# Startup reordering across queues and engines, and tighter interleaving of transposes, splits and FFN products in the group loop

A Trainium2 kernel in raw Bass, reviewed for correctness before it was run.

## The reference

~~~python
import numpy as np
import jax
import jax.numpy as jnp
def _softmax(x, axis=-1):
    return jax.nn.softmax(x, axis=axis)
def _gelu(x):
    return jax.nn.gelu(x, approximate=True)
def _silu(x):
    return jax.nn.silu(x)
def _sigmoid(x):
    return jax.nn.sigmoid(x)
def _layernorm(x, axis=-1, eps=1e-05):
    m = jnp.mean(x, axis=axis, keepdims=True)
    v = jnp.var(x, axis=axis, keepdims=True)
    return (x - m) / jnp.sqrt(v + eps)
def _scatter_add(tgt, idx, src, axis=0):
    return tgt.at[idx].add(src)
def _segment_sum(src, seg, n):
    return jax.ops.segment_sum(src, seg, n)
kernel_name = 'mk_adaln_ffn_d1_seqx_r8_5aa765'
def setup_inputs(seed: int=0):
    np.random.seed(seed)
    _w = jnp.asarray
    def _rec_inputs():
        import jax
        import jax.numpy as jnp
        _rk = jax.random.key(seed)
        x = -0.000125 + 0.9999 * jax.random.normal(jax.random.fold_in(_rk, 1), (128, 32, 512), jnp.float32)
        _lenS = 32 - jax.random.randint(jax.random.fold_in(_rk, 7), (128,), 0, max(1, 32 // 4) + 1, jnp.int32)
        _lenS2 = 32 - jax.random.randint(jax.random.fold_in(_rk, 8), (128,), 0, max(1, 32 // 4) + 1, jnp.int32)
        cond_128 = 0.0061147 + 1.02565 * jax.random.normal(jax.random.fold_in(_rk, 11), (128, 128), jnp.float32)
        fside_S_0 = -0.022604 + 0.987366 * jax.random.normal(jax.random.fold_in(_rk, 12), (32,), jnp.float32)
        return (x, cond_128, fside_S_0)
    x, cond_128, fside_S_0 = _rec_inputs()
    def _L0_cond_setup():
        import jax, jax.numpy as jnp
        import numpy as np
        from jax import lax
        N, C_IN, L = (32, 32, 512)
        C_OUT, K, GROUPS = (32, 9, 4)
        C_DIM, PAD, STRIDE = (128, 4, 1)
        key = jax.random.key(seed)
        k1, k2, k3, k4, k5 = jax.random.split(key, 5)
        x = jax.random.normal(k1, (N, C_IN, L), dtype=jnp.float32)
        c = jax.random.normal(k2, (N, C_DIM), dtype=jnp.float32)
        weight = jax.random.normal(k3, (C_OUT, C_IN // GROUPS, K), dtype=jnp.float32)
        c_weight = jax.random.normal(k4, (C_OUT, C_DIM), dtype=jnp.float32)
        bias = jax.random.normal(k5, (C_OUT,), dtype=jnp.float32)
        return {'x': x, 'c': c, 'weight': weight, 'c_weight': c_weight, 'bias': bias}
    _L0_cond_all = _L0_cond_setup()
    _L0_cond_in = {k: v for k, v in _L0_cond_all.items() if k in ('weight', 'c_weight')}
    del _L0_cond_all
    def _L0_ffn_setup():
        import jax, jax.numpy as jnp
        import numpy as np
        B_, S, D_IN, D_OUT = (4, 256, 512, 512)
        N, RANK, ALPHA = (8, 16, 32)
        SCALE = ALPHA / RANK
        key = jax.random.key(seed)
        kx, ka, kb, kw, kbias = jax.random.split(key, 5)
        x = jax.random.normal(kx, (B_, S, D_IN), dtype=jnp.float32)
        lora_A = jax.random.normal(ka, (N, RANK, D_IN), dtype=jnp.float32) * (1.0 / np.sqrt(D_IN))
        lora_B = jax.random.normal(kb, (N, D_OUT, RANK), dtype=jnp.float32) * (1.0 / np.sqrt(RANK))
        W = jax.random.normal(kw, (D_OUT, D_IN), dtype=jnp.float32) * (1.0 / np.sqrt(D_IN))
        bias = jax.random.normal(kbias, (D_OUT,), dtype=jnp.float32) * 0.01
        lora_weights = jnp.full((N,), 1.0 / N, dtype=jnp.float32)
        return {'x': x, 'lora_A': lora_A, 'lora_B': lora_B, 'W': W, 'bias': bias, 'lora_weights': lora_weights}
    _L0_ffn_all = _L0_ffn_setup()
    _L0_ffn_in = {k: v for k, v in _L0_ffn_all.items() if k in ('lora_A', 'lora_B', 'W', 'bias', 'lora_weights')}
    del _L0_ffn_all
    return {'x': x, 'cond_128': cond_128, 'fside_S_0': fside_S_0, 'L0_cond_weight': _L0_cond_in['weight'], 'L0_cond_c_weight': _L0_cond_in['c_weight'], 'L0_ffn_lora_A': _L0_ffn_in['lora_A'], 'L0_ffn_lora_B': _L0_ffn_in['lora_B'], 'L0_ffn_W': _L0_ffn_in['W'], 'L0_ffn_bias': _L0_ffn_in['bias'], 'L0_ffn_lora_weights': _L0_ffn_in['lora_weights']}
def reference(x, cond_128, fside_S_0, L0_cond_weight, L0_cond_c_weight, L0_ffn_lora_A, L0_ffn_lora_B, L0_ffn_W, L0_ffn_bias, L0_ffn_lora_weights):
    import jax
    import jax.numpy as jnp
    def _L0_cond_ref(x, c, weight, c_weight, bias):
        import jax, jax.numpy as jnp
        import numpy as np
        from jax import lax
        N, C_IN, L = (32, 32, 512)
        C_OUT, K, GROUPS = (32, 9, 4)
        C_DIM, PAD, STRIDE = (128, 4, 1)
        out = lax.conv_general_dilated(x, weight, window_strides=(STRIDE,), padding=[(PAD, PAD)], dimension_numbers=('NCH', 'OIH', 'NCH'), feature_group_count=GROUPS)
        ctx = jnp.einsum('nd,od->no', c, c_weight)
        out = out + ctx[:, :, None] + bias[None, :, None]
        return out
    def _L0_ffn_ref(x, lora_A, lora_B, W, bias, lora_weights):
        import jax, jax.numpy as jnp
        import numpy as np
        B_, S, D_IN, D_OUT = (4, 256, 512, 512)
        N, RANK, ALPHA = (8, 16, 32)
        SCALE = ALPHA / RANK
        h = jnp.einsum('bsd,nrd->nbsr', x, lora_A)
        coef = (SCALE * lora_weights)[:, None, None]
        lora_out = jnp.einsum('nbsr,nor->bso', h, lora_B * coef)
        base = jnp.einsum('bsd,od->bso', x, W) + bias
        return base + lora_out
    x = x + _L0_ffn_ref(_L0_cond_ref(x, cond_128, L0_cond_weight, L0_cond_c_weight, fside_S_0), L0_ffn_lora_A, L0_ffn_lora_B, L0_ffn_W, L0_ffn_bias, L0_ffn_lora_weights)
    return x
_drawn_inputs = setup_inputs
def setup_inputs(seed=0):
    import zlib
    import numpy as np
    out = dict(_drawn_inputs(seed))
    spreads = {'L0_ffn_lora_weights': (0.125, 0.2)}
    factors = {'L0_ffn_bias': 64.0}
    for name, (base, spread) in spreads.items():
        noise = np.random.default_rng([zlib.crc32(name.encode()), seed]).standard_normal(out[name].shape)
        drawn = base * np.exp(spread * noise) if base else spread * noise
        out[name] = jnp.asarray(drawn.astype(out[name].dtype))
    for name, factor in factors.items():
        out[name] = (out[name] * factor).astype(out[name].dtype)
    return out
~~~

## The kernel before

This version passed the check below.

~~~python
from contextlib import ExitStack
import concourse.bass as bass
from concourse import mybir
ALU = mybir.AluOpType
ACT = mybir.ActivationFunctionType
F32 = mybir.dt.float32
F32R = mybir.dt.float32r
P = 128
def adaln_ffn(
    nc: bass.Bass,
    x: bass.AP,
    cond: bass.AP,
    chan_bias: bass.AP,
    conv_w: bass.AP,
    ctx_w: bass.AP,
    lora_a: bass.AP,
    lora_b: bass.AP,
    ffn_w: bass.AP,
    ffn_bias: bass.AP,
    lora_weights: bass.AP,
    out: bass.AP,
):
    N, C, L = x.shape
    OUT_CH, CG, TAPS = conv_w.shape
    GROUPS = C // CG
    NL, RANK, _ = lora_a.shape
    M = ffn_w.shape[0]
    LORA_SCALE = 32.0 / RANK
    S = P // CG
    PAD = TAPS // 2
    J = S + TAPS - 1
    CHUNK = 512 // CG
    Q = L // CHUNK
    TPC = CHUNK // S
    EDGE = PAD * CG
    KT = L // P
    MT = M // P
    RING = 4
    TOEP_SP = 10
    assert N == P and OUT_CH == C and NL * RANK == P and Q == CG and Q % RING == 0 and M == 512
    with ExitStack() as ctx:
        def sb(name, shape, dt=F32):
            return ctx.enter_context(nc.sbuf_tensor(name, shape, dt))
        def ps(name, shape):
            return ctx.enter_context(nc.psum_tensor(name, shape, F32))
        def sem(name):
            return ctx.enter_context(nc.semaphore(name))
        ident = sb("ident", [P, P])
        xres = sb("xres", [P, C, L])
        xtile = sb("xtile", [P, RING, TPC, S * CG])
        xt = sb("xt", [P, Q, TPC * P])
        conv = sb("conv", [P, CG, L])
        ct_hi = sb("ct_hi", [P, CG, KT * P], F32R)
        ct_lo = sb("ct_lo", [P, CG, KT * P], F32R)
        wt_hi = sb("wt_hi", [P, KT, M], F32R)
        wt_lo = sb("wt_lo", [P, KT, M], F32R)
        toep_rev = sb("toep_rev", [P, GROUPS, CG, J])
        toep = sb("toep", [P, GROUPS, J, CG])
        toep_first = sb("toep_first", [P, GROUPS, J - 2 * PAD, CG])
        toep_wrap = sb("toep_wrap", [P, GROUPS, 2 * PAD, CG])
        w_nat = sb("w_nat", [P, MT, L])
        a_nat = sb("a_nat", [P, L])
        b_nat = sb("b_nat", [P, NL, MT, RANK])
        b_col = sb("b_col", [P, MT, NL * RANK])
        bt = sb("bt", [P, M])
        lw_rows = sb("lw_rows", [P, NL])
        cond_nat = sb("cond_nat", [P, P])
        ctxw_nat = sb("ctxw_nat", [C, P])
        cond_t = sb("cond_t", [P, P + C])
        chan_bias_rows = sb("chan_bias_rows", [P, C])
        row_bias = sb("row_bias", [P, C])
        ffn_bias_rows = sb("ffn_bias_rows", [P, M])
        ps_xt = ps("ps_xt", [P, 2, 512])
        ps_conv = ps("ps_conv", [P, 2, 512])
        ps_ct = ps("ps_ct", [P, 2, 512])
        ps_y = ps("ps_y", [P, 2, 512])
        x0_in = [sem(f"x0_in{i}") for i in range(4)]
        x_in = sem("x_in")
        toep_zero = sem("toep_zero")
        toep_in = sem("toep_in")
        toep_in_pool = sem("toep_in_pool")
        w_in = sem("w_in")
        a_in = sem("a_in")
        b_in = sem("b_in")
        lw_in = sem("lw_in")
        cond_in = sem("cond_in")
        chan_bias_in = sem("chan_bias_in")
        ffn_bias_in = sem("ffn_bias_in")
        ident_zero = sem("ident_zero")
        ident_ready = sem("ident_ready")
        toep_copied = sem("toep_copied")
        toep_ready = sem("toep_ready")
        cond_t_ps = sem("cond_t_ps")
        cond_t_ready = sem("cond_t_ready")
        ctx_ps = sem("ctx_ps")
        row_bias_ready = sem("row_bias_ready")
        b_col_ready = sem("b_col_ready")
        bt_ps = sem("bt_ps")
        bt_ready = sem("bt_ready")
        wt_ps = sem("wt_ps")
        wt_hi_ready = sem("wt_hi_ready")
        wt_lo_ready = sem("wt_lo_ready")
        xres_ready = sem("xres_ready")
        xtile_ready = sem("xtile_ready")
        xt_ps = sem("xt_ps")
        xt_ready = sem("xt_ready")
        conv_ps = sem("conv_ps")
        conv_ready = sem("conv_ready")
        ct_ps = sem("ct_ps")
        ct_hi_ready = sem("ct_hi_ready")
        ct_lo_ready = sem("ct_lo_ready")
        y_ps = sem("y_ps")
        y_ready = sem("y_ready")
        out_done = sem("out_done")
        def nth(g, i):
            return CG * g + i
        def wait_for(eng, s, count):
            if not isinstance(count, int) or count > 0:
                eng.wait_ge(s, count)
        def load_toeplitz(eng, s, arrived):
            eng.dma_start(toep_rev[s * CG:(s + 1) * CG, :, :, S - 1 - s:S - 1 - s + TAPS]
                          .rearrange("c g o k -> c (g o) k"),
                          conv_w.rearrange("o c k -> c o k")).then_inc(arrived, 16)
        def x_part(g, lo, hi):
            part = xres[:, bass.ds(nth(g, 0), CG), lo:hi]
            return part.rearrange("p c (t s) -> p t c s", s=min(S, hi - lo))
        def tile_part(q, t0, t1, s0, s1):
            return xtile[:, q % RING, t0:t1, :].rearrange("p t (s c) -> p t c s", c=CG)[:, :, :, s0:s1]
        block = ctx.enter_context(nc.Block())
        @block.sync
        def _(sp):
            def load_quarter(i):
                part = slice(i * L // 4, (i + 1) * L // 4)
                sp.dma_start(xres[:, 0:CG, part], x[:, 0:CG, part]).then_inc(x0_in[i], 16)
            load_quarter(0)
            load_quarter(3)
            sp.dma_start(w_nat[:], ffn_w.rearrange("(p t) l -> p t l", t=MT)).then_inc(w_in, 16)
            sp.wait_ge(toep_zero, 1)
            for s in range(TOEP_SP):
                load_toeplitz(sp, s, toep_in)
            sp.dma_start(a_nat[:], lora_a.rearrange("i r l -> (i r) l")).then_inc(a_in, 16)
            load_quarter(1)
            load_quarter(2)
            sp.dma_start(ffn_bias_rows[:], ffn_bias.rearrange("(a m) -> a m", a=1).to_broadcast([P, M])
                         ).then_inc(ffn_bias_in, 16)
            for g in range(1, GROUPS):
                if g > 1:
                    sp.wait_ge(x_in, 16 * (g - 1))
                sp.dma_start(xres[:, g * CG:(g + 1) * CG, :], x[:, g * CG:(g + 1) * CG, :]).then_inc(x_in, 16)
            def store_pair(g, o):
                sp.wait_ge(y_ready, nth(g, o + 2))
                sp.dma_start(out[:, bass.ds(nth(g, o), 2), :],
                             xres[:, bass.ds(nth(g, o), 2), :]).then_inc(out_done, 16)
            with sp.Fori(0, GROUPS) as g:
                for o in range(0, CG, 2):
                    store_pair(g, o)
            sp.wait_ge(out_done, 16 * C // 2)
        @block.gpsimd
        def _(pool):
            nc.gpsimd.memset(toep_rev[:], 0.0).then_inc(toep_zero, 1)
            nc.gpsimd.memset(ident[:], 0.0).then_inc(ident_zero, 1)
            pool.wait_ge(ident_zero, 1)
            nc.gpsimd.affine_select(out=ident[:], in_=ident[:], compare_op=ALU.not_equal, fill=1.0, base=0,
                                    pattern=[[-1, P]], channel_multiplier=1).then_inc(ident_ready, 1)
            for s in range(TOEP_SP, S):
                load_toeplitz(pool, s, toep_in_pool)
            pool.wait_ge(ffn_bias_in, 16)
            PIECE = CG // 4
            def add_bias(g, i):
                part = xres[:, bass.ds(nth(g, PIECE * i), PIECE), :]
                nc.gpsimd.tensor_tensor(part, part, ffn_bias_rows[:].unsqueeze(1).to_broadcast([P, PIECE, M]),
                                        ALU.add).then_inc(xres_ready, 1)
            pool.wait_ge(xtile_ready, Q)
            for i in range(4):
                add_bias(0, i)
            with pool.Fori(1, GROUPS) as g:
                pool.wait_ge(xtile_ready, nth(g, Q))
                for i in reversed(range(4)):
                    add_bias(g, i)
        @block.scalar
        def _(act):
            act.dma_start(b_nat[:], lora_b.rearrange("i (p t) r -> p i t r", t=MT)).then_inc(b_in, 16)
            act.dma_start(lw_rows[:], lora_weights.rearrange("(a i) -> a i", a=1).to_broadcast([P, NL])
                          ).then_inc(lw_in, 16)
            act.dma_start(cond_nat[:], cond).then_inc(cond_in, 16)
            act.dma_start(ctxw_nat[:], ctx_w).then_inc(cond_in, 16)
            act.dma_start(chan_bias_rows[:], chan_bias.rearrange("(a m) -> a m", a=1).to_broadcast([P, C])
                          ).then_inc(chan_bias_in, 16)
            def order_x(g, q):
                n = nth(g, q)
                wait_for(act, xt_ps, n - RING + 1)
                if q == 0:
                    nc.scalar.copy(tile_part(0, 0, 1, 0, PAD), x_part(g, L - PAD, L))
                    nc.scalar.copy(tile_part(0, 0, 1, PAD, S), x_part(g, 0, S - PAD))
                    last = nc.scalar.copy(tile_part(0, 1, TPC, 0, S), x_part(g, S - PAD, CHUNK - PAD))
                else:
                    last = nc.scalar.copy(tile_part(q, 0, TPC, 0, S), x_part(g, q * CHUNK - PAD, (q + 1) * CHUNK - PAD))
                last.then_inc(xtile_ready, 1)
            def xt_out(g, q):
                act.wait_ge(xt_ps, nth(g, q + 1))
                nc.scalar.copy(xt[:, q, :], ps_xt[:, q % 2, :]).then_inc(xt_ready, 1)
            def c_hi(g, o):
                act.wait_ge(ct_ps, nth(g, o + 1))
                nc.scalar.copy(ct_hi[:, o, :], ps_ct[:, o % 2, :]).then_inc(ct_hi_ready, 1)
            act.wait_ge(x0_in[0], 16)
            act.wait_ge(x0_in[3], 16)
            order_x(0, 0)
            order_x(0, 1)
            xt_out(0, 0)
            xt_out(0, 1)
            act.wait_ge(cond_t_ps, 2)
            nc.scalar.copy(cond_t[:], ps_ct[:, 0, 0:P + C]).then_inc(cond_t_ready, 1)
            act.wait_ge(x0_in[1], 16)
            order_x(0, 2)
            order_x(0, 3)
            xt_out(0, 2)
            for lt in range(KT):
                act.wait_ge(wt_ps, lt + 1)
                nc.scalar.copy(wt_hi[:, lt, :], ps_y[:, lt % 2, :].rearrange("l (t p) -> l p t", t=MT)
                               ).then_inc(wt_hi_ready, 1)
            for q in range(4, Q):
                if q == 4:
                    act.wait_ge(x0_in[2], 16)
                order_x(0, q)
                xt_out(0, q - 1)
            xt_out(0, Q - 1)
            for o in range(CG // 2):
                c_hi(0, o)
            with act.Fori(1, GROUPS) as g:
                act.wait_ge(x_in, 16 * g)
                order_x(g, 0)
                order_x(g, 1)
                xt_out(g, 0)
                c_hi(g - 1, 4)
                c_hi(g - 1, 5)
                order_x(g, 2)
                xt_out(g, 1)
                c_hi(g - 1, 6)
                c_hi(g - 1, 7)
                for q in range(2, Q - 1):
                    order_x(g, q + 1)
                    xt_out(g, q)
                xt_out(g, Q - 1)
                for o in range(CG // 2):
                    c_hi(g, o)
            for o in range(CG // 2, CG):
                c_hi(GROUPS - 1, o)
        @block.vector
        def _(dve):
            def c_lo(g, o):
                dve.wait_ge(ct_hi_ready, nth(g, o + 1))
                nc.vector.tensor_tensor(ct_lo[:, o, :], ps_ct[:, o % 2, :],
                                        ct_hi[:, o, :].bitcast(F32), ALU.subtract).then_inc(ct_lo_ready, 1)
            def conv_out(g, q):
                dve.wait_ge(conv_ps, nth(g, q + 1))
                if q == 0:
                    wait_for(dve, ct_ps, nth(g, 0))
                nc.vector.tensor_tensor(
                    conv[:, :, q * CHUNK:(q + 1) * CHUNK],
                    ps_conv[:, q % 2, :].rearrange("p (l o) -> p o l", o=CG),
                    row_bias[:, bass.ds(g * CG, CG)].unsqueeze(2).to_broadcast([P, CG, CHUNK]),
                    ALU.add).then_inc(conv_ready, 1)
            def y_out(g, o):
                dve.wait_ge(y_ps, nth(g, o + 1))
                if o == 0:
                    dve.wait_ge(xres_ready, 4 * g + 4)
                row = xres[:, bass.ds(nth(g, o), 1), :].rearrange("p a m -> p (a m)")
                nc.vector.tensor_tensor(row, ps_y[:, o % 2, :], row, ALU.add).then_inc(y_ready, 1)
            nc.vector.memset(toep_wrap[:], 0.0).then_inc(toep_copied, 1)
            dve.wait_ge(b_in, 16)
            dve.wait_ge(lw_in, 16)
            for t in range(MT):
                nc.vector.tensor_tensor(b_col[:, t, :].rearrange("p (i r) -> p i r", i=NL), b_nat[:, :, t, :],
                                        lw_rows[:].unsqueeze(2).to_broadcast([P, NL, RANK]), ALU.mult
                                        ).then_inc(b_col_ready, 1)
            dve.wait_ge(ctx_ps, 1)
            dve.wait_ge(chan_bias_in, 16)
            nc.vector.tensor_tensor(row_bias[:], ps_ct[:, 1, 0:C], chan_bias_rows[:], ALU.add
                                    ).then_inc(row_bias_ready, 1)
            dve.wait_ge(bt_ps, 1)
            nc.vector.tensor_scalar(bt[:], ps_ct[:, 0, :], LORA_SCALE, None, ALU.mult).then_inc(bt_ready, 1)
            for lt in range(KT):
                dve.wait_ge(wt_hi_ready, lt + 1)
                nc.vector.tensor_tensor(wt_lo[:, lt, :], ps_y[:, lt % 2, :].rearrange("l (t p) -> l p t", t=MT),
                                        wt_hi[:, lt, :].bitcast(F32), ALU.subtract).then_inc(wt_lo_ready, 1)
            dve.wait_ge(toep_in, 16 * TOEP_SP)
            dve.wait_ge(toep_in_pool, 16 * (S - TOEP_SP))
            for g in range(GROUPS):
                nc.vector.tensor_copy(toep[:, g, :, :], toep_rev[:, g, :, ::-1].rearrange("p o j -> p j o")
                                      ).then_inc(toep_copied, 1)
            dve.wait_ge(toep_copied, GROUPS + 1)
            nc.vector.tensor_copy(toep_first[:], toep[:, :, 2 * PAD:J, :]).then_inc(toep_copied, 1)
            nc.vector.tensor_copy(toep_wrap[0:EDGE], toep[0:EDGE, :, 0:2 * PAD, :]).then_inc(toep_ready, 1)
            dve.wait_ge(toep_copied, GROUPS + 2)
            nc.vector.memset(toep_first[0:EDGE], 0.0).then_inc(toep_ready, 1)
            dve.wait_ge(row_bias_ready, 1)
            for q in range(Q):
                conv_out(0, q)
            for o in range(CG // 2):
                c_lo(0, o)
            with dve.Fori(1, GROUPS) as g:
                y_out(g - 1, 0)
                c_lo(g - 1, 4)
                c_lo(g - 1, 5)
                y_out(g - 1, 1)
                c_lo(g - 1, 6)
                c_lo(g - 1, 7)
                y_out(g - 1, 2)
                conv_out(g, 0)
                y_out(g - 1, 3)
                conv_out(g, 1)
                conv_out(g, 2)
                y_out(g - 1, 4)
                conv_out(g, 3)
                conv_out(g, 4)
                y_out(g - 1, 5)
                conv_out(g, 5)
                conv_out(g, 6)
                conv_out(g, 7)
                y_out(g - 1, 6)
                c_lo(g, 0)
                c_lo(g, 1)
                y_out(g - 1, 7)
                c_lo(g, 2)
                c_lo(g, 3)
            last = GROUPS - 1
            y_out(last, 0)
            c_lo(last, 4)
            c_lo(last, 5)
            y_out(last, 1)
            c_lo(last, 6)
            c_lo(last, 7)
            for o in range(2, CG):
                y_out(last, o)
        @block.tensor
        def _(pe):
            def transpose_x(g, q):
                n = nth(g, q)
                pe.wait_ge(xtile_ready, n + 1)
                wait_for(pe, xt_ready, n - 1)
                for t in range(TPC):
                    mm = nc.tensor.transpose(ps_xt[:, q % 2, t * P:(t + 1) * P], xtile[:, q % RING, t, :], ident[:])
                mm.then_inc(xt_ps, 1)
            def convolve(g, q):
                n = nth(g, q)
                pe.wait_ge(xt_ready, nth(g, min(q + 2, Q)))
                wait_for(pe, conv_ready, n - 1)
                def product(slot, tile, matrix, lo, hi, start=False):
                    return nc.tensor.matmul(ps_conv[:, q % 2, lo * CG:hi * CG], xt[:, slot, tile * P:(tile + 1) * P],
                                            matrix.rearrange("p a j o -> p (a j o)"),
                                            start=start, stop=False, skip_group_check=True)
                here = bass.ds(g, 1)
                if q == 0:
                    product(q, 0, toep_first[:, here, :, :], 0, J - 2 * PAD, start=True)
                else:
                    product(q, 0, toep[:, here, 2 * PAD:J, :], 0, J - 2 * PAD, start=True)
                for t in range(1, TPC):
                    product(q, t, toep[:, here, :, :], t * S - 2 * PAD, t * S - 2 * PAD + J)
                if q < Q - 1:
                    mm = product(q + 1, 0, toep[:, here, 0:2 * PAD, :], CHUNK - 2 * PAD, CHUNK)
                else:
                    mm = product(0, 0, toep_wrap[:, here, :, :], CHUNK - 2 * PAD, CHUNK)
                mm.then_inc(conv_ps, 1)
            def transpose_conv(g, o):
                n = nth(g, o)
                wait_for(pe, ct_lo_ready, n - 1)
                for lt in range(KT):
                    if o == 0 and lt == 0:
                        pe.wait_ge(conv_ready, nth(g, Q - Q // KT))
                    if o == 0 and lt == KT - 1:
                        pe.wait_ge(conv_ready, nth(g, Q))
                    mm = nc.tensor.transpose(ps_ct[:, o % 2, lt * P:(lt + 1) * P],
                                             conv[:, o, lt * P:(lt + 1) * P], ident[:])
                mm.then_inc(ct_ps, 1)
            def ffn(g, o):
                n = nth(g, o)
                if o < 2:
                    pe.wait_ge(ct_lo_ready, nth(g, 2 * o + 2))
                else:
                    pe.wait_ge(ct_lo_ready, n + 1)
                    pe.wait_ge(y_ready, n - 1)
                for lt in range(KT):
                    for ct, wt in ((ct_hi, wt_hi), (ct_hi, wt_lo), (ct_lo, wt_hi)):
                        mm = nc.tensor.matmul(ps_y[:, o % 2, :], ct[:, o, lt * P:(lt + 1) * P], wt[:, lt, :],
                                              start=(lt == 0 and ct is ct_hi and wt is wt_hi),
                                              stop=(lt == KT - 1 and ct is ct_lo))
                mm.then_inc(y_ps, 1)
            pe.wait_ge(ident_ready, 1)
            transpose_x(0, 0)
            transpose_x(0, 1)
            pe.wait_ge(cond_in, 32)
            nc.tensor.transpose(ps_ct[:, 0, 0:P], cond_nat[:], ident[:]).then_inc(cond_t_ps, 1)
            nc.tensor.transpose(ps_ct[:, 0, P:P + C], ctxw_nat[:], ident[0:C, 0:C]).then_inc(cond_t_ps, 1)
            pe.wait_ge(cond_t_ready, 1)
            nc.tensor.matmul(ps_ct[:, 1, 0:C], cond_t[:, 0:P], cond_t[:, P:P + C], start=True, stop=True
                             ).then_inc(ctx_ps, 1)
            transpose_x(0, 2)
            pe.wait_ge(b_col_ready, MT)
            for t in range(MT):
                mm = nc.tensor.transpose(ps_ct[:, 0, t * P:(t + 1) * P], b_col[:, t, :], ident[:])
            mm.then_inc(bt_ps, 1)
            pe.wait_ge(w_in, 16)
            pe.wait_ge(a_in, 16)
            pe.wait_ge(bt_ready, 1)
            for lt in range(KT):
                wait_for(pe, wt_lo_ready, lt - 1)
                for t in range(MT):
                    nc.tensor.matmul(ps_y[:, lt % 2, t * P:(t + 1) * P], w_nat[:, t, lt * P:(lt + 1) * P], ident[:],
                                     start=(t == 0), stop=False, skip_group_check=True)
                nc.tensor.matmul(ps_y[:, lt % 2, :], a_nat[:, lt * P:(lt + 1) * P], bt[:],
                                 start=False, stop=True, skip_group_check=True).then_inc(wt_ps, 1)
            pe.wait_ge(toep_ready, 2)
            for q in range(3, Q):
                convolve(0, q - 3)
                transpose_x(0, q)
            for q in range(Q - 3, Q):
                convolve(0, q)
            for o in range(CG // 2):
                transpose_conv(0, o)
            pe.wait_ge(wt_lo_ready, KT)
            with pe.Fori(1, GROUPS) as g:
                ffn(g - 1, 0)
                transpose_x(g, 0)
                transpose_conv(g - 1, 4)
                transpose_conv(g - 1, 5)
                ffn(g - 1, 1)
                transpose_x(g, 1)
                transpose_conv(g - 1, 6)
                transpose_conv(g - 1, 7)
                ffn(g - 1, 2)
                transpose_x(g, 2)
                convolve(g, 0)
                transpose_x(g, 3)
                ffn(g - 1, 3)
                convolve(g, 1)
                transpose_x(g, 4)
                convolve(g, 2)
                ffn(g - 1, 4)
                transpose_x(g, 5)
                convolve(g, 3)
                transpose_x(g, 6)
                convolve(g, 4)
                ffn(g - 1, 5)
                transpose_x(g, 7)
                convolve(g, 5)
                convolve(g, 6)
                convolve(g, 7)
                ffn(g - 1, 6)
                transpose_conv(g, 0)
                transpose_conv(g, 1)
                ffn(g - 1, 7)
                transpose_conv(g, 2)
                transpose_conv(g, 3)
            last = GROUPS - 1
            ffn(last, 0)
            transpose_conv(last, 4)
            transpose_conv(last, 5)
            ffn(last, 1)
            transpose_conv(last, 6)
            transpose_conv(last, 7)
            for o in range(2, CG):
                ffn(last, o)
_INS = ['x', 'cond_128', 'fside_S_0', 'L0_cond_weight', 'L0_cond_c_weight', 'L0_ffn_lora_A', 'L0_ffn_lora_B',
        'L0_ffn_W', 'L0_ffn_bias', 'L0_ffn_lora_weights']
_OUTS = [((128, 32, 512), 'float32')]
def kernel(**inputs):
    import numpy as _np
    import concourse.bacc as _bacc
    from concourse import mybir as _mybir
    from concourse.bass_utils import run_bass_kernel_spmd as _run
    nc = _bacc.Bacc("TRN2", target_bir_lowering=False, num_devices=1)
    arrays, args = {}, []
    for name in _INS:
        a = _np.ascontiguousarray(inputs[name])
        arrays[f"in_{name}_dram"] = a
        args.append(nc.dram_tensor(f"in_{name}_dram", a.shape, _mybir.dt.from_np(a.dtype), kind="ExternalInput").ap())
    for i, (shape, dtype) in enumerate(_OUTS):
        dt = _mybir.dt.from_np(_np.dtype(dtype))
        args.append(nc.dram_tensor(f"out_{i}_dram", shape, dt, kind="ExternalOutput").ap())
    adaln_ffn(nc, *args)
    r = _run(nc, [arrays], core_ids=[0])
    got = tuple(r.results[0][f"out_{i}_dram"] for i in range(len(_OUTS)))
    return got[0]
~~~

## The change

The change shortens startup. The first two input chunks are put in order on the Vector engine, the conditioning loads move to the SP queue between the others, and the merged-weight products, the context product and the first convolutions are interleaved, with the Vector-side split of the weights moved into helpers. In the steady loop only two conv transposes are done ahead of a group, so each FFN product follows its own hi/lo split instead of waiting for a batch of them. The last pair of output channels is stored as two single-channel DMAs so that the tail drains sooner.

~~~diff
--- before.py
+++ after.py
@@ -125,37 +125,56 @@
             part = xres[:, bass.ds(nth(g, 0), CG), lo:hi]
             return part.rearrange("p c (t s) -> p t c s", s=min(S, hi - lo))
         def tile_part(q, t0, t1, s0, s1):
             return xtile[:, q % RING, t0:t1, :].rearrange("p t (s c) -> p t c s", c=CG)[:, :, :, s0:s1]
+        def order_x(eng, copy, g, q):
+            wait_for(eng, xt_ps, nth(g, q - RING + 1))
+            if q == 0:
+                copy(tile_part(0, 0, 1, 0, PAD), x_part(g, L - PAD, L))
+                copy(tile_part(0, 0, 1, PAD, S), x_part(g, 0, S - PAD))
+                last = copy(tile_part(0, 1, TPC, 0, S), x_part(g, S - PAD, CHUNK - PAD))
+            else:
+                last = copy(tile_part(q, 0, TPC, 0, S), x_part(g, q * CHUNK - PAD, (q + 1) * CHUNK - PAD))
+            last.then_inc(xtile_ready, 1)
         block = ctx.enter_context(nc.Block())
         @block.sync
         def _(sp):
             def load_quarter(i):
                 part = slice(i * L // 4, (i + 1) * L // 4)
                 sp.dma_start(xres[:, 0:CG, part], x[:, 0:CG, part]).then_inc(x0_in[i], 16)
             load_quarter(0)
             load_quarter(3)
+            sp.wait_ge(toep_zero, 1)
+            for s in range(TOEP_SP // 2):
+                load_toeplitz(sp, s, toep_in)
             sp.dma_start(w_nat[:], ffn_w.rearrange("(p t) l -> p t l", t=MT)).then_inc(w_in, 16)
-            sp.wait_ge(toep_zero, 1)
-            for s in range(TOEP_SP):
+            sp.dma_start(a_nat[:], lora_a.rearrange("i r l -> (i r) l")).then_inc(a_in, 16)
+            for s in range(TOEP_SP // 2, TOEP_SP):
                 load_toeplitz(sp, s, toep_in)
-            sp.dma_start(a_nat[:], lora_a.rearrange("i r l -> (i r) l")).then_inc(a_in, 16)
             load_quarter(1)
+            sp.dma_start(cond_nat[:], cond).then_inc(cond_in, 16)
+            sp.dma_start(ctxw_nat[:], ctx_w).then_inc(cond_in, 16)
+            sp.dma_start(chan_bias_rows[:], chan_bias.rearrange("(a m) -> a m", a=1).to_broadcast([P, C])
+                         ).then_inc(chan_bias_in, 16)
             load_quarter(2)
             sp.dma_start(ffn_bias_rows[:], ffn_bias.rearrange("(a m) -> a m", a=1).to_broadcast([P, M])
                          ).then_inc(ffn_bias_in, 16)
             for g in range(1, GROUPS):
                 if g > 1:
                     sp.wait_ge(x_in, 16 * (g - 1))
                 sp.dma_start(xres[:, g * CG:(g + 1) * CG, :], x[:, g * CG:(g + 1) * CG, :]).then_inc(x_in, 16)
-            def store_pair(g, o):
-                sp.wait_ge(y_ready, nth(g, o + 2))
-                sp.dma_start(out[:, bass.ds(nth(g, o), 2), :],
-                             xres[:, bass.ds(nth(g, o), 2), :]).then_inc(out_done, 16)
-            with sp.Fori(0, GROUPS) as g:
+            def store(g, o, channels):
+                sp.wait_ge(y_ready, nth(g, o + channels))
+                sp.dma_start(out[:, bass.ds(nth(g, o), channels), :],
+                             xres[:, bass.ds(nth(g, o), channels), :]).then_inc(out_done, 16)
+            with sp.Fori(0, GROUPS - 1) as g:
                 for o in range(0, CG, 2):
-                    store_pair(g, o)
-            sp.wait_ge(out_done, 16 * C // 2)
+                    store(g, o, 2)
+            for o in range(0, CG - 2, 2):
+                store(GROUPS - 1, o, 2)
+            store(GROUPS - 1, CG - 2, 1)
+            store(GROUPS - 1, CG - 1, 1)
+            sp.wait_ge(out_done, 16 * (C // 2 + 1))
         @block.gpsimd
         def _(pool):
             nc.gpsimd.memset(toep_rev[:], 0.0).then_inc(toep_zero, 1)
             nc.gpsimd.memset(ident[:], 0.0).then_inc(ident_zero, 1)
@@ -181,70 +200,59 @@
         def _(act):
             act.dma_start(b_nat[:], lora_b.rearrange("i (p t) r -> p i t r", t=MT)).then_inc(b_in, 16)
             act.dma_start(lw_rows[:], lora_weights.rearrange("(a i) -> a i", a=1).to_broadcast([P, NL])
                           ).then_inc(lw_in, 16)
-            act.dma_start(cond_nat[:], cond).then_inc(cond_in, 16)
-            act.dma_start(ctxw_nat[:], ctx_w).then_inc(cond_in, 16)
-            act.dma_start(chan_bias_rows[:], chan_bias.rearrange("(a m) -> a m", a=1).to_broadcast([P, C])
-                          ).then_inc(chan_bias_in, 16)
-            def order_x(g, q):
-                n = nth(g, q)
-                wait_for(act, xt_ps, n - RING + 1)
-                if q == 0:
-                    nc.scalar.copy(tile_part(0, 0, 1, 0, PAD), x_part(g, L - PAD, L))
-                    nc.scalar.copy(tile_part(0, 0, 1, PAD, S), x_part(g, 0, S - PAD))
-                    last = nc.scalar.copy(tile_part(0, 1, TPC, 0, S), x_part(g, S - PAD, CHUNK - PAD))
-                else:
-                    last = nc.scalar.copy(tile_part(q, 0, TPC, 0, S), x_part(g, q * CHUNK - PAD, (q + 1) * CHUNK - PAD))
-                last.then_inc(xtile_ready, 1)
             def xt_out(g, q):
                 act.wait_ge(xt_ps, nth(g, q + 1))
                 nc.scalar.copy(xt[:, q, :], ps_xt[:, q % 2, :]).then_inc(xt_ready, 1)
             def c_hi(g, o):
                 act.wait_ge(ct_ps, nth(g, o + 1))
                 nc.scalar.copy(ct_hi[:, o, :], ps_ct[:, o % 2, :]).then_inc(ct_hi_ready, 1)
-            act.wait_ge(x0_in[0], 16)
-            act.wait_ge(x0_in[3], 16)
-            order_x(0, 0)
-            order_x(0, 1)
-            xt_out(0, 0)
-            xt_out(0, 1)
-            act.wait_ge(cond_t_ps, 2)
-            nc.scalar.copy(cond_t[:], ps_ct[:, 0, 0:P + C]).then_inc(cond_t_ready, 1)
-            act.wait_ge(x0_in[1], 16)
-            order_x(0, 2)
-            order_x(0, 3)
-            xt_out(0, 2)
-            for lt in range(KT):
+            def w_hi(lt):
                 act.wait_ge(wt_ps, lt + 1)
                 nc.scalar.copy(wt_hi[:, lt, :], ps_y[:, lt % 2, :].rearrange("l (t p) -> l p t", t=MT)
                                ).then_inc(wt_hi_ready, 1)
+            xt_out(0, 0)
+            xt_out(0, 1)
+            act.wait_ge(x0_in[1], 16)
+            order_x(act, nc.scalar.copy, 0, 2)
+            w_hi(0)
+            order_x(act, nc.scalar.copy, 0, 3)
+            w_hi(1)
+            act.wait_ge(cond_t_ps, 2)
+            nc.scalar.copy(cond_t[:], ps_ct[:, 0, 0:P + C]).then_inc(cond_t_ready, 1)
+            xt_out(0, 2)
+            w_hi(2)
+            act.wait_ge(x0_in[2], 16)
+            order_x(act, nc.scalar.copy, 0, 4)
+            xt_out(0, 3)
+            w_hi(3)
             for q in range(4, Q):
-                if q == 4:
-                    act.wait_ge(x0_in[2], 16)
-                order_x(0, q)
-                xt_out(0, q - 1)
-            xt_out(0, Q - 1)
-            for o in range(CG // 2):
+                if q + 1 < Q:
+                    order_x(act, nc.scalar.copy, 0, q + 1)
+                xt_out(0, q)
+            for o in range(2):
                 c_hi(0, o)
             with act.Fori(1, GROUPS) as g:
                 act.wait_ge(x_in, 16 * g)
-                order_x(g, 0)
-                order_x(g, 1)
+                order_x(act, nc.scalar.copy, g, 0)
+                c_hi(g - 1, 2)
                 xt_out(g, 0)
+                order_x(act, nc.scalar.copy, g, 1)
+                c_hi(g - 1, 3)
                 c_hi(g - 1, 4)
                 c_hi(g - 1, 5)
-                order_x(g, 2)
                 xt_out(g, 1)
+                order_x(act, nc.scalar.copy, g, 2)
                 c_hi(g - 1, 6)
                 c_hi(g - 1, 7)
                 for q in range(2, Q - 1):
-                    order_x(g, q + 1)
+                    order_x(act, nc.scalar.copy, g, q + 1)
                     xt_out(g, q)
                 xt_out(g, Q - 1)
-                for o in range(CG // 2):
-                    c_hi(g, o)
-            for o in range(CG // 2, CG):
+                c_hi(g, 0)
+                c_hi(g, 1)
+            for o in range(2, CG):
                 c_hi(GROUPS - 1, o)
         @block.vector
         def _(dve):
             def c_lo(g, o):
@@ -265,25 +273,25 @@
                 if o == 0:
                     dve.wait_ge(xres_ready, 4 * g + 4)
                 row = xres[:, bass.ds(nth(g, o), 1), :].rearrange("p a m -> p (a m)")
                 nc.vector.tensor_tensor(row, ps_y[:, o % 2, :], row, ALU.add).then_inc(y_ready, 1)
+            def w_lo(lt):
+                dve.wait_ge(wt_hi_ready, lt + 1)
+                nc.vector.tensor_tensor(wt_lo[:, lt, :], ps_y[:, lt % 2, :].rearrange("l (t p) -> l p t", t=MT),
+                                        wt_hi[:, lt, :].bitcast(F32), ALU.subtract).then_inc(wt_lo_ready, 1)
+            dve.wait_ge(x0_in[0], 16)
+            dve.wait_ge(x0_in[3], 16)
+            order_x(dve, nc.vector.tensor_copy, 0, 0)
+            order_x(dve, nc.vector.tensor_copy, 0, 1)
             nc.vector.memset(toep_wrap[:], 0.0).then_inc(toep_copied, 1)
             dve.wait_ge(b_in, 16)
             dve.wait_ge(lw_in, 16)
             for t in range(MT):
                 nc.vector.tensor_tensor(b_col[:, t, :].rearrange("p (i r) -> p i r", i=NL), b_nat[:, :, t, :],
                                         lw_rows[:].unsqueeze(2).to_broadcast([P, NL, RANK]), ALU.mult
                                         ).then_inc(b_col_ready, 1)
-            dve.wait_ge(ctx_ps, 1)
-            dve.wait_ge(chan_bias_in, 16)
-            nc.vector.tensor_tensor(row_bias[:], ps_ct[:, 1, 0:C], chan_bias_rows[:], ALU.add
-                                    ).then_inc(row_bias_ready, 1)
             dve.wait_ge(bt_ps, 1)
-            nc.vector.tensor_scalar(bt[:], ps_ct[:, 0, :], LORA_SCALE, None, ALU.mult).then_inc(bt_ready, 1)
-            for lt in range(KT):
-                dve.wait_ge(wt_hi_ready, lt + 1)
-                nc.vector.tensor_tensor(wt_lo[:, lt, :], ps_y[:, lt % 2, :].rearrange("l (t p) -> l p t", t=MT),
-                                        wt_hi[:, lt, :].bitcast(F32), ALU.subtract).then_inc(wt_lo_ready, 1)
+            nc.vector.tensor_scalar(bt[:], ps_ct[:, 1, :], LORA_SCALE, None, ALU.mult).then_inc(bt_ready, 1)
             dve.wait_ge(toep_in, 16 * TOEP_SP)
             dve.wait_ge(toep_in_pool, 16 * (S - TOEP_SP))
             for g in range(GROUPS):
                 nc.vector.tensor_copy(toep[:, g, :, :], toep_rev[:, g, :, ::-1].rearrange("p o j -> p j o")
@@ -293,46 +301,52 @@
             nc.vector.tensor_copy(toep_wrap[0:EDGE], toep[0:EDGE, :, 0:2 * PAD, :]).then_inc(toep_ready, 1)
             dve.wait_ge(toep_copied, GROUPS + 2)
             nc.vector.memset(toep_first[0:EDGE], 0.0).then_inc(toep_ready, 1)
             dve.wait_ge(row_bias_ready, 1)
-            for q in range(Q):
+            w_lo(0)
+            w_lo(1)
+            dve.wait_ge(ctx_ps, 1)
+            dve.wait_ge(chan_bias_in, 16)
+            nc.vector.tensor_tensor(row_bias[:], ps_ct[:, 1, 0:C], chan_bias_rows[:], ALU.add
+                                    ).then_inc(row_bias_ready, 1)
+            dve.wait_ge(row_bias_ready, 1)
+            w_lo(2)
+            conv_out(0, 0)
+            w_lo(3)
+            for q in range(1, Q):
                 conv_out(0, q)
-            for o in range(CG // 2):
+            for o in range(2):
                 c_lo(0, o)
             with dve.Fori(1, GROUPS) as g:
                 y_out(g - 1, 0)
+                c_lo(g - 1, 2)
+                c_lo(g - 1, 3)
+                y_out(g - 1, 1)
                 c_lo(g - 1, 4)
                 c_lo(g - 1, 5)
-                y_out(g - 1, 1)
+                y_out(g - 1, 2)
                 c_lo(g - 1, 6)
                 c_lo(g - 1, 7)
-                y_out(g - 1, 2)
+                y_out(g - 1, 3)
                 conv_out(g, 0)
-                y_out(g - 1, 3)
                 conv_out(g, 1)
+                y_out(g - 1, 4)
                 conv_out(g, 2)
-                y_out(g - 1, 4)
                 conv_out(g, 3)
+                y_out(g - 1, 5)
                 conv_out(g, 4)
-                y_out(g - 1, 5)
                 conv_out(g, 5)
                 conv_out(g, 6)
                 conv_out(g, 7)
                 y_out(g - 1, 6)
                 c_lo(g, 0)
+                y_out(g - 1, 7)
                 c_lo(g, 1)
-                y_out(g - 1, 7)
-                c_lo(g, 2)
-                c_lo(g, 3)
             last = GROUPS - 1
-            y_out(last, 0)
-            c_lo(last, 4)
-            c_lo(last, 5)
-            y_out(last, 1)
-            c_lo(last, 6)
-            c_lo(last, 7)
-            for o in range(2, CG):
+            for o in range(CG):
                 y_out(last, o)
+                if o + 2 < CG:
+                    c_lo(last, o + 2)
         @block.tensor
         def _(pe):
             def transpose_x(g, q):
                 n = nth(g, q)
@@ -373,12 +387,10 @@
                                              conv[:, o, lt * P:(lt + 1) * P], ident[:])
                 mm.then_inc(ct_ps, 1)
             def ffn(g, o):
                 n = nth(g, o)
-                if o < 2:
-                    pe.wait_ge(ct_lo_ready, nth(g, 2 * o + 2))
-                else:
-                    pe.wait_ge(ct_lo_ready, n + 1)
+                pe.wait_ge(ct_lo_ready, n + 1)
+                if o > 1:
                     pe.wait_ge(y_ready, n - 1)
                 for lt in range(KT):
                     for ct, wt in ((ct_hi, wt_hi), (ct_hi, wt_lo), (ct_lo, wt_hi)):
                         mm = nc.tensor.matmul(ps_y[:, o % 2, :], ct[:, o, lt * P:(lt + 1) * P], wt[:, lt, :],
@@ -387,80 +399,82 @@
                 mm.then_inc(y_ps, 1)
             pe.wait_ge(ident_ready, 1)
             transpose_x(0, 0)
             transpose_x(0, 1)
-            pe.wait_ge(cond_in, 32)
-            nc.tensor.transpose(ps_ct[:, 0, 0:P], cond_nat[:], ident[:]).then_inc(cond_t_ps, 1)
-            nc.tensor.transpose(ps_ct[:, 0, P:P + C], ctxw_nat[:], ident[0:C, 0:C]).then_inc(cond_t_ps, 1)
-            pe.wait_ge(cond_t_ready, 1)
-            nc.tensor.matmul(ps_ct[:, 1, 0:C], cond_t[:, 0:P], cond_t[:, P:P + C], start=True, stop=True
-                             ).then_inc(ctx_ps, 1)
-            transpose_x(0, 2)
             pe.wait_ge(b_col_ready, MT)
             for t in range(MT):
-                mm = nc.tensor.transpose(ps_ct[:, 0, t * P:(t + 1) * P], b_col[:, t, :], ident[:])
+                mm = nc.tensor.transpose(ps_ct[:, 1, t * P:(t + 1) * P], b_col[:, t, :], ident[:])
             mm.then_inc(bt_ps, 1)
-            pe.wait_ge(w_in, 16)
-            pe.wait_ge(a_in, 16)
-            pe.wait_ge(bt_ready, 1)
-            for lt in range(KT):
+            def merge_w(lt):
                 wait_for(pe, wt_lo_ready, lt - 1)
                 for t in range(MT):
                     nc.tensor.matmul(ps_y[:, lt % 2, t * P:(t + 1) * P], w_nat[:, t, lt * P:(lt + 1) * P], ident[:],
                                      start=(t == 0), stop=False, skip_group_check=True)
                 nc.tensor.matmul(ps_y[:, lt % 2, :], a_nat[:, lt * P:(lt + 1) * P], bt[:],
                                  start=False, stop=True, skip_group_check=True).then_inc(wt_ps, 1)
+            pe.wait_ge(w_in, 16)
+            pe.wait_ge(a_in, 16)
+            pe.wait_ge(bt_ready, 1)
+            merge_w(0)
+            merge_w(1)
+            pe.wait_ge(cond_in, 32)
+            nc.tensor.transpose(ps_ct[:, 0, 0:P], cond_nat[:], ident[:]).then_inc(cond_t_ps, 1)
+            nc.tensor.transpose(ps_ct[:, 0, P:P + C], ctxw_nat[:], ident[0:C, 0:C]).then_inc(cond_t_ps, 1)
+            transpose_x(0, 2)
+            pe.wait_ge(cond_t_ready, 1)
+            nc.tensor.matmul(ps_ct[:, 1, 0:C], cond_t[:, 0:P], cond_t[:, P:P + C], start=True, stop=True
+                             ).then_inc(ctx_ps, 1)
+            merge_w(2)
             pe.wait_ge(toep_ready, 2)
-            for q in range(3, Q):
+            convolve(0, 0)
+            transpose_x(0, 3)
+            merge_w(3)
+            for q in range(4, Q):
                 convolve(0, q - 3)
                 transpose_x(0, q)
             for q in range(Q - 3, Q):
                 convolve(0, q)
-            for o in range(CG // 2):
-                transpose_conv(0, o)
+            transpose_conv(0, 0)
+            transpose_conv(0, 1)
             pe.wait_ge(wt_lo_ready, KT)
             with pe.Fori(1, GROUPS) as g:
                 ffn(g - 1, 0)
+                transpose_conv(g - 1, 2)
                 transpose_x(g, 0)
+                transpose_conv(g - 1, 3)
+                ffn(g - 1, 1)
                 transpose_conv(g - 1, 4)
                 transpose_conv(g - 1, 5)
-                ffn(g - 1, 1)
                 transpose_x(g, 1)
+                ffn(g - 1, 2)
                 transpose_conv(g - 1, 6)
                 transpose_conv(g - 1, 7)
-                ffn(g - 1, 2)
+                ffn(g - 1, 3)
                 transpose_x(g, 2)
                 convolve(g, 0)
                 transpose_x(g, 3)
-                ffn(g - 1, 3)
                 convolve(g, 1)
+                ffn(g - 1, 4)
                 transpose_x(g, 4)
                 convolve(g, 2)
-                ffn(g - 1, 4)
                 transpose_x(g, 5)
                 convolve(g, 3)
+                ffn(g - 1, 5)
                 transpose_x(g, 6)
                 convolve(g, 4)
-                ffn(g - 1, 5)
                 transpose_x(g, 7)
                 convolve(g, 5)
                 convolve(g, 6)
                 convolve(g, 7)
                 ffn(g - 1, 6)
                 transpose_conv(g, 0)
+                ffn(g - 1, 7)
                 transpose_conv(g, 1)
-                ffn(g - 1, 7)
-                transpose_conv(g, 2)
-                transpose_conv(g, 3)
             last = GROUPS - 1
-            ffn(last, 0)
-            transpose_conv(last, 4)
-            transpose_conv(last, 5)
-            ffn(last, 1)
-            transpose_conv(last, 6)
-            transpose_conv(last, 7)
-            for o in range(2, CG):
+            for o in range(CG):
                 ffn(last, o)
+                if o + 2 < CG:
+                    transpose_conv(last, o + 2)
 _INS = ['x', 'cond_128', 'fside_S_0', 'L0_cond_weight', 'L0_cond_c_weight', 'L0_ffn_lora_A', 'L0_ffn_lora_B',
         'L0_ffn_W', 'L0_ffn_bias', 'L0_ffn_lora_weights']
 _OUTS = [((128, 32, 512), 'float32')]
 def kernel(**inputs):
~~~

## The check

The check is the build for the chip, then a run in the instruction-level simulator with its race detector on. The run must end, and the outputs must be finite and agree with the reference within bounds. The ways it can end:

A. it passes
B. a data race: two accesses to the same memory (SBUF, PSUM or DRAM) that nothing orders, a PSUM bank conflict among them
C. a semaphore race: a wait that different increments can meet, or an increment or clear that is not ordered with a wait and can change what the wait sees
D. deadlock or hang: instructions wait on each other for ever, whether the build finds the cycle, the simulator stops, or the run times out
E. NaN or inf turns up in an output or on the way
F. wrong values: finite, but they differ from the reference by more than the check allows
G. a read of memory that was never written or still holds another tile's data, or an access out of bounds
H. the build refuses the kernel: no space, an operand or instruction that the hardware rules do not allow, or a check of the builder such as low-precision accumulation
I. the chip stops the program with an error

## The review, before the run

**Vector startup order (most doubtful place).** The row-bias block used to sit before the `bt` scaling. It now sits after the two weight splits. After the `toep_first[0:EDGE]` memset, the Vector stream reads:

1. `dve.wait_ge(row_bias_ready, 1)`
2. `w_lo(0)`, `w_lo(1)`
3. `dve.wait_ge(ctx_ps, 1)`, `dve.wait_ge(chan_bias_in, 16)`
4. the `row_bias` add with `.then_inc(row_bias_ready, 1)`
5. `dve.wait_ge(row_bias_ready, 1)` again

The first wait is the old one, left in place. The only increment of `row_bias_ready` in the kernel is step 4, on the same in-order stream and behind that wait. The semaphore is 0 at step 1 and nothing else can raise it, so Vector stops there for good.

The rest then stops too:
- PE runs `merge_w(0)`, `merge_w(1)`, the condition transposes, `transpose_x(0, 2)` and the context product. `merge_w(2)` then needs `wt_lo_ready >= 1`, which comes from `w_lo(0)`.
- ScalarE gets as far as `w_hi(2)`, which needs `wt_ps >= 3`.
- Pool waits for `xtile_ready >= 8` and at most 4 arrive.
- SP reaches its store loop and waits on `y_ready`.

**Whether anything fails before that point.**
- `xtile_ready` now has two producers. ScalarE's first increment, in `order_x(..., 0, 2)`, follows `xt_out(0, 1)`. That waits for `xt_ps >= 2`, and PE gives the second only after `xtile_ready >= 2`, so both Vector increments come first.
- ScalarE's chunk 2 reads columns 124 to 187. Columns 124 to 127 belong to quarter 0, which ScalarE no longer waits for directly. Vector's `x0_in[0]` wait, then `xtile_ready`, then `xt_ps` order it.
- `xtile` slot 0 is rewritten by chunk 4 after `xt_ps >= 1`. Safe.
- `ps_ct` bank 1 holds the LoRA transposes, then the context product. PE waits for `bt_ready` before the latter. Bank 0 holds only the condition transposes, and `cond_t_ps >= 2` guards the ScalarE copy.
- `ps_y` bank 0 is read by ScalarE after `wt_ps` and by Vector after `wt_hi_ready`. `merge_w(2)` waits for `wt_lo_ready`. Safe.
- SP's `toep_rev` loads still wait for `toep_zero`. The 10 SP loads and 6 Pool loads match `16 * TOEP_SP` and `16 * (S - TOEP_SP)`.
- The Vector copies use the same access patterns that ScalarE used, all fp32 in SBUF, and every byte they read has been loaded.

**Steady loop, read as if startup finished.**
- `ffn(g, 0)` and `ffn(g, 1)` have no `y_ready` wait. On Vector, `c_lo(g, 0)` follows `y_out(g-1, 6)` and `c_lo(g, 1)` follows `y_out(g-1, 7)`, so `ct_lo_ready >= n + 1` protects both `ps_y` banks. For group 0, `wt_lo_ready >= KT` does.
- `ct_hi` and `ct_lo` slots are rewritten only after PE issues `transpose_conv(g, o)`, which follows `ffn(g-1, o)`. Safe.
- `conv` is rewritten after `ct_ps >= 8g`, which covers all eight transposes of the previous group.
- `transpose_conv` waits for `ct_lo_ready >= n - 1`. Each split it needs, after the first two of group 0, comes after a `y_out` whose FFN was already issued, so the wait for that FFN closes no cycle with it.
- Stores: 3 × 4 pairs, 3 pairs and 2 singles make 17, and the wait is `16 * (C // 2 + 1)` = 16 × 17.

**Numerics.** The arithmetic is unchanged: the same hi/lo products and the same fp32 transposes.

The place that deserves the least trust is the first `dve.wait_ge(row_bias_ready, 1)`, ahead of `w_lo(0)`. No other engine can satisfy it.

Chances: A 1%, B 1%, C 1%, D 95%, E 0%, F 1%, G 0%, H 1%, I 0%.

Forecast: D

## The result

The version deadlocked.

~~~text
DeadlockException: Deadlock detected!
simulate(): machine quiescent with 30 timeline(s) still parked — deadlock:
  core 0 I-1297: parked on SemWait { wait: SyncWait { sync_type: semaphore, id: 139, ant_name: Some("y_ready"), wait_mode: sem_ge_reg, wait_value: None, wait_reg: Some("SP_tmp_85") }, receive_overhead_ns: 0 }
  core 0 I-154: parked on SemWait { wait: SyncWait { sync_type: semaphore, id: 130, ant_name: Some("xtile_ready"), wait_mode: sem_ge_imm, wait_value: Some(8), wait_reg: None }, receive_overhead_ns: 35 }
  core 0 I-155: parked on DeviceAcquire { device: Engine { engine: Pool, component: WAIT_STAGE }, role: OTHER, parts: DeviceParts { mask: 65535, mode: 0 } }
  core 0 I-156: parked on DeviceAcquire { device: Engine { engine: Pool, component: WAIT_STAGE }, role: OTHER, parts: DeviceParts { mask: 65535, mode: 0 } }
  core 0 I-157: parked on DeviceAcquire { device: Engine { engine: Pool, component: WAIT_STAGE }, role: OTHER, parts: DeviceParts { mask: 65535, mode: 0 } }
  core 0 I-159: parked on DeviceAcquire { device: Engine { engine: Pool, component: WAIT_STAGE }, role: OTHER, parts: DeviceParts { mask: 65535, mode: 0 } }
  core 0 I-224: parked on SemWait { wait: SyncWait { sync_type: semaphore, id: 126, ant_name: Some("wt_ps"), wait_mode: sem_ge_imm, wait_value: Some(3), wait_reg: None }, receive_overhead_ns: 8 }
  core 0 I-226: parked on DeviceAcquire { device: Engine { engine: Activation, component: WAIT_STAGE }, role: OTHER, parts: DeviceParts { mask: 65535, mode: 0 } }
  core 0 I-451: parked on SemWait { wait: SyncWait { sync_type: semaphore, id: 122, ant_name: Some("row_bias_ready"), wait_mode: sem_ge_imm, wait_value: Some(1), wait_reg: None }, receive_overhead_ns: 11 }
  core 0 I-706: parked on DeviceAcquire { device: Engine { engine: PE, component: WAIT_STAGE }, role: OTHER, parts: DeviceParts { mask: 65535, mode: 0 } }
  core 0 I-706: parked on SemWait { wait: SyncWait { sync_type: semaphore, id: 128, ant_name: Some("wt_lo_ready"), wait_mode: sem_ge_imm, wait_value: Some(1), wait_reg: None }, receive_overhead_ns: 29 }
  core 0 I-707: parked on DeviceAcquire { device: Engine { engine: PE, component: WAIT_STAGE }, role: OTHER, parts: DeviceParts { mask: 65535, mode: 0 } }
  core 0 I-708: parked on DeviceAcquire { device: Engine { engine: PE, component: WAIT_STAGE }, role: OTHER, parts: DeviceParts { mask: 65535, mode: 0 } }
  core 0 I-709: parked on DeviceAcquire { device: Engine { engine: PE, component: WAIT_STAGE }, role: OTHER, parts: DeviceParts { mask: 65535, mode: 0 } }
[cut]
~~~

## The repair

A later version passed the same check. Against the failing version:

~~~diff
--- before.py
+++ after.py
@@ -301,7 +301,6 @@
             nc.vector.tensor_copy(toep_wrap[0:EDGE], toep[0:EDGE, :, 0:2 * PAD, :]).then_inc(toep_ready, 1)
             dve.wait_ge(toep_copied, GROUPS + 2)
             nc.vector.memset(toep_first[0:EDGE], 0.0).then_inc(toep_ready, 1)
-            dve.wait_ge(row_bias_ready, 1)
             w_lo(0)
             w_lo(1)
             dve.wait_ge(ctx_ps, 1)
~~~

## Why

**Cause.** In the Vector stream, the kernel before the change had this order: the `row_bias` add with `.then_inc(row_bias_ready, 1)`, the `bt` scaling, the weight splits, the Toeplitz copies, then `dve.wait_ge(row_bias_ready, 1)`. The increment stood ahead of the wait.

The change took the add out of its early place and put it after the first two weight splits, with a second wait behind it. The old wait stayed where it was, as an unchanged line of the diff. The Vector stream now reads:

1. `nc.vector.memset(toep_first[0:EDGE], 0.0).then_inc(toep_ready, 1)`
2. `dve.wait_ge(row_bias_ready, 1)`
3. `w_lo(0)`, `w_lo(1)`
4. the waits on `ctx_ps` and `chan_bias_in`
5. the `row_bias` add, the only instruction in the kernel that increments `row_bias_ready`
6. `dve.wait_ge(row_bias_ready, 1)`

Waiter (2) and holder (5) are on one engine, and the waiter comes first. The semaphore stays at 0, so (5) is never reached. The tool shows this as I-451, parked on `row_bias_ready` with `sem_ge_imm` and value 1.

**How the others stop.** Each other semaphore wait in the printed part of the list follows from that one:

- **PE.** It passes `merge_w(0)`, `merge_w(1)`, the condition transposes, `transpose_x(0, 2)` and the context product. `merge_w(2)` then waits for `wt_lo_ready >= 1`, which `w_lo(0)` would give. The tool shows I-706 on `wt_lo_ready`, value 1.
- **ScalarE.** `w_hi(2)` waits for `wt_ps >= 3`, and PE has given two. The tool shows I-224 on `wt_ps`, value 3.
- **Pool.** It waits for `xtile_ready >= 8`. Vector gave chunks 0 and 1, and ScalarE gave 2 and 3. Chunk 4 stands behind `w_hi(2)`, so the count is 4. The tool shows I-154 with value 8.
- **SP.** Its store waits on `y_ready`, and no FFN product has been evacuated. The tool shows I-1297.

PE issues the context product before the wait at which it is parked, and SP issues the `chan_bias_rows` load before its store loop. The data for the `row_bias` add was therefore not what was missing. Only Vector's own wait held the add back. The `WAIT_STAGE` entries printed belong to instructions of Pool, ScalarE and PE: one carries the id of the parked I-706 itself, and the others have higher ids than the semaphore wait shown for their engine.

**Repair.** It deletes one line, the first `dve.wait_ge(row_bias_ready, 1)`. Vector then runs `w_lo(0)` and `w_lo(1)`, waits for `ctx_ps` and `chan_bias_in`, and does the add. The first split also frees PE for `merge_w(2)`.

This is a cure and not a silenced check. Neither split reads `row_bias`, so the deleted wait protected nothing in its new position. The first reader is `conv_out(0, 0)`, and it still stands behind the second wait, after the add. That wait orders Vector's write before Vector's own read.

The repair changes nothing else. The moved loads, the Vector ordering copies, the new interleaving and the split last stores are the same in the version that passed, so none of them causes a failure in this check. The failing run itself never reached the group loop on Vector or PE.

**Not settled.** The list of parked entries is cut, and the value in the `y_ready` wait register is not printed. Neither affects the cause.

## On a chip

Yes, a chip would hang too: the wait and the only increment are in one engine's program, in the wrong order, and no other engine or DMA raises the semaphore. The Trainium skill's page on debugging hangs lists unsatisfiable semaphore waits as a cause of kernel hangs, ending in an execute timeout. No chip run is shown.

## The review in hindsight

The review was right, and gave the cause as well as the letter. The deciding step was to write out the Vector stream after the change, line by line. It then asked who else raises the semaphore: "The only increment of `row_bias_ready` in the kernel is step 4, on the same in-order stream and behind that wait."

It also predicted where the other engines would stop: `wt_lo_ready >= 1` on PE, `wt_ps >= 3` on ScalarE, `xtile_ready >= 8` on Pool with at most 4 arrived, and `y_ready` on SP. The tool's list has each of these waits, with those wait values where it prints one; it does not print how many increments had arrived.

The checks it closed as safe, from the startup hand-overs and the loop to the 17 stores, fit the later pass, since the repair removes only the one wait. No real flaw shows.

## What to carry to other kernels

When a change moves an instruction that increments a semaphore, list every wait on that semaphore again, including waits that the diff shows as unchanged context. For a semaphore whose only producer is on the engine that waits, read that engine's program from the top: the increments that a wait counts must come before it. If the move brings its own wait, check whether the old one still guards a reader or now stands ahead of the producer.
